# A change to a kernel

A Trainium2 kernel in raw Bass. Each change is traced through the code before it is run; then its result is given, and at the end why.

## The inputs

From the reference program:

~~~python
kernel_name = 'mk_conv_preact_d2_conv_nchw256_r4_b4fd0d'
~~~

The reference program's inputs, by name, type and shape:

~~~text
x: float32 [8, 64, 24, 24]
L0_conv_w_off: float32 [128, 64, 3, 3]
L0_conv_gamma: float32 [64]
L0_conv_beta: float32 [64]
L0_conv_w_pw: float32 [64, 64]
L1_conv_w1: float32 [8, 64]
L1_conv_b1: float32 [8]
L1_conv_w2: float32 [64, 8]
L1_conv_b2: float32 [64]
~~~

## The kernel

This version passes the check below. Parts that the changes do not touch are left out, as marked.

~~~python
import concourse.bass as bass
from concourse import mybir
from contextlib import ExitStack
def deform_conv_then_covariance_attention(nc, x, w_off, gamma, beta, w_pw, w1, b1, w2, b2, out):
    f32 = mybir.dt.float32
    i32 = mybir.dt.int32
    u32 = mybir.dt.uint32
    ALU = mybir.AluOpType
    ACT = mybir.ActivationFunctionType
    AXX = mybir.AxisListType.X
    MAX = bass.bass_isa.ReduceOp.max
    P = 128
    B, C, H, W = x.shape
    HID = w1.shape[0]
    T = B // 2
    PIX = H * W
    HH = H // 2
    Q = HH * W
    GR = W + 4
    GN = GR * GR
    GW = GR * (GR + 1)
    MR, MC = HH + 2, W + 2
    NP = HH // 2
    BANK = 512
    TP = Q // 3
    MAGIC = 1.5 * 2.0 ** 23
# ... lines 27 to 32 left out
    STATS = 6
# ... lines 34 to 38 left out
    with ctx:
        def sb(name, shape, dt=f32):
            return ctx.enter_context(nc.sbuf_tensor(name, shape, dt))
        def sem(name):
            return ctx.enter_context(nc.semaphore(name))
# ... lines 44 to 58 left out
        ident = sb("ident", [P, P])
# ... lines 60 to 71 left out
        iotaq = sb("position", [P, B, Q])
        iotag = sb("map_coordinate", [P, W])
        f_row0 = sb("offset_row_base", [P, 1])
        chan = sb("channel", [P, 1])
        rowcol0 = sb("first_row_col", [P, 2])
# ... lines 77 to 84 left out
        pos = sb("positive_offsets", [P, 2, 2, Q])
        far = sb("largest_abs_offset", [P, B, Q])
        dx = sb("x_differences", [P, 2, MR, MC - 1])
        hrow = sb("rows_at_x", [P, 2, 3, Q])
        mrow = sb("neighbour_row", [P, 2, Q])
        vd = sb("row_difference", [P, Q])
        xd = sb("sampled", [P, B, Q])
        top8 = sb("top8", [P, 8])
        at8 = sb("at8", [P, 8], u32)
        zero = sb("zero", [P, 1])
        count = sb("far_count", [P, 1])
# ... lines 96 to 106 stand in the diff
        gidx = sb("gather_rows", [P, 2], u32)
        slo = sb("slot_offset", [P, 2])
        slm = sb("slot_map", [P, GR, GR])
        tent = sb("slot_tents", [P, 2, W])
        slrow = sb("slot_rows", [P, W])
        slval = sb("slot_value", [P, 1])
        sums = sb("bn_sums", [P, 2, 2])
        mom = sb("bn_moments", [P, 2])
        g2 = sb("bn_channel", [P, 2])
        bnv = sb("bn_scalars", [P, 4])
        xr = sb("relu_out", [P, B, Q])
# ... lines 118 to 124 left out
        xn = sb("centered", [P, B, Q])
# ... lines 126 to 130 left out
        S = sb("ns_s", [P, T, C])
        X = sb("ns_u_and_factor", [P, T, 1 + C])
# ... lines 133 to 138 left out
        yo = sb("result", [P, B, Q])
        gmap_d = nc.dram_tensor("gmap_scratch", [B * C, GN], f32).ap()
        off_d = nc.dram_tensor("offset_scratch", [P * B * Q, 2], f32).ap()
        off_dv = off_d.rearrange("(p b q) k -> p b (q k)", p=P, b=B)
        ps = ctx.enter_context(nc.psum_tensor("ps", [P, 8, BANK], f32))
        pstat = ps[:, 4, :]
# ... lines 145 to 149 left out
        pcov = [ps[:, bank, 0:T // 2 * P].rearrange("p (t c) -> p t c", c=P) for bank in COV_BANK]
        places = pstat[:, 224:224 + Q]
# ... lines 152 to 159 left out
        dve_steps = sem("dve_steps")
        act_steps = sem("act_steps")
        consts = sem("constants_ready")
        positions_ok = sem("positions_ready")
# ... lines 164 to 193 left out
        pool_held = sem("pool_held")
        loop_steps = sem("far_loop_steps")
        late_steps = sem("dve_late_steps")
        slot_put = sem("slot_values_put")
        after_steps = sem("after_rounds_steps")
        far_ok = sem("largest_offsets_ready")
        mask_ok = sem("far_masks_ready")
        places_ps = sem("far_places_in_psum")
        counts_ok = sem("far_images_and_places_counted")
        counts_ps = sem("far_counts_in_psum")
        most_ok = sem("most_far_counts_ready")
        zeroed = sem("far_samples_zeroed")
        sums_ok = sem("bn_sums_ready")
        count_ok = sem("far_count_ready")
        rounds_max_ok = sem("far_count_max_ready")
        rounds_ok = sem("rounds_ready")
# ... lines 210 to 215 stand in the diff
        bn_sd = sem("bn_std_ready")
        bn_ok = sem("bn_scale_ready")
        xr_ok = sem("relu_out_ready")
        pw_ok = sem("pointwise_in_psum")
        x1_stats_ok = sem("x1_statistics_taken")
        x1_early = sem("x1_copied_by_act")
        x1_late = sem("x1_copied_by_dve")
        gn2_mv = sem("gn2_mean_var_ready")
        gn2_ps = sem("gn2_group_in_psum")
        gn2_q = sem("gn2_second_moment_ready")
# ... lines 226 to 250 left out
        class Steps:
            def __init__(self, eng, s, base=0, carrier=None):
                self.eng, self.s, self.base, self.n, self.carrier = eng, s, base, 0, carrier
            def then(self, ins):
                self.n = self.n + 1
                ins.then_inc(self.s, 1)
            def wait(self):
                self.eng.wait_ge(self.s, self.base + self.n)
                if self.carrier is not None:
                    self.eng.sem_inc(self.carrier, 1)
            def link(self, ins):
                self.then(ins)
                self.wait()
        def interior(b, p0, r0, c0):
            return gmap[p0:p0 + C, b, 0:GN].rearrange("p (r k) -> p r k", k=GR)[:, r0:r0 + H, c0:c0 + W]
        def conv_window(image_map, first, pairs):
            win = image_map[:, first:first + 2 * GR * pairs].rearrange("p (m k) -> p m k", k=2 * GR)
            return win[:, :, 0:2 * (GR - 2)].rearrange("p m (a k) -> p m a k", a=2)[:, :, :, 0:W]
        def windows(ap, n, step):
            return bass.AP(ap.tensor, ap.offset, [list(ap.ap[0]), [step, n]] + [list(d) for d in ap.ap[1:]])
        def a_level(g):
            t0, t1 = NS_HALF[g]
            return ps[:, Q_BANK[g], 0:(t1 - t0) * (1 + C)].rearrange("p (t c) -> p t c", c=1 + C)
        def b_level(g):
            t0, t1 = NS_HALF[g]
            return ps[:, S_BANK[g], 0:(t1 - t0) * (1 + C)].rearrange("p (t c) -> p t c", c=1 + C)
        def rows(ap):
# ... lines 278 to 283 stand in the diff
            sp.dma_start(xp_[:, 0, :], x_pair[:, 0, :]).then_inc(x_in[0], 16)
            sp.wait_ge(x_in[0], 16)
            for t in range(1, T):
                sp.dma_start(xp_[:, t, :], x_pair[:, t, :]).then_inc(x_in[t], 16)
            def copy_half_map(b):
                for hh in range(2):
                    first = GR * (1 + HH * hh) + 1
                    sp.dma_start(hmap[C * hh:C * hh + C, b].rearrange("p r k -> p (r k)"),
                                 gmap[0:C, b, first:first + MR * GR]).then_inc(half_map_in[b], 16)
            def save_map(b):
                sp.dma_start(gmap_d[bass.ds(b * C, C), :], gmap[0:C, b, 0:GN]).then_inc(gmap_saved, 16)
# ... lines 295 to 309 left out
            for first, end in OUT_GROUPS:
# ... lines 311 to 313 left out
                for hh in range(2):
                    sp.dma_start(out_half[hh][:, first:end, :],
                                 yo[C * hh:C * hh + C, first:end, :]).then_inc(out_done, 16)
# ... lines 317 to 320 left out
        def _(pool):
            steps = Steps(pool, pool_steps)
            nc.gpsimd.memset(gmap[:, :, 0:2 * GR + 2], 0.0).then_inc(maps_zero, 1)
            nc.gpsimd.memset(gmap[:, :, (H + 1) * GR + 2:GW], 0.0).then_inc(maps_zero, 1)
            nc.gpsimd.memset(windows(gmap[:, :, 3 * GR - 2:3 * GR + 2], H - 1, GR), 0.0).then_inc(maps_zero, 1)
            whole = dict(allow_small_or_imprecise_dtypes=True)
            steps.link(nc.gpsimd.iota(iotaq[:], [[1, B * Q]], base=0, channel_multiplier=0, **whole))
            steps.link(nc.gpsimd.iota(iotag[:], [[1, W]], base=1, channel_multiplier=0, **whole))
            steps.link(nc.gpsimd.iota(f_row0[:], [[0, 1]], base=0, channel_multiplier=B * Q, **whole))
            steps.link(nc.gpsimd.iota(rowcol0[:, 1:2], [[0, 1]], base=1, channel_multiplier=0, **whole))
            for hh in range(2):
                half = slice(C * hh, C * hh + C)
                steps.link(nc.gpsimd.iota(chan[half], [[0, 1]], base=0, channel_multiplier=1, **whole))
                steps.link(nc.gpsimd.iota(rowcol0[half, 0:1], [[0, 1]], base=1 + HH * hh, channel_multiplier=0,
                                          **whole))
            steps.link(nc.gpsimd.iota(weight64[:], [[C, B]], base=0, channel_multiplier=0, **whole))
            pool.sem_inc(positions_ok, 1)
            pool.wait_ge(wpn_zero, 1)
            for hh in range(2):
                half = slice(C * hh, C * hh + C)
                pool.dma_start(wpn[half, half], w_pw).then_inc(small_in, 16)
                pool.dma_start(w1n[:, hh, :], w1).then_inc(small_in, 16)
                pool.dma_start(w2n[half, :], w2).then_inc(small_in, 16)
                pool.dma_start(gb[half, 0:1], gamma.rearrange("(c k) -> c k", k=1)).then_inc(small_in, 16)
                pool.dma_start(gb[half, 1:2], beta.rearrange("(c k) -> c k", k=1)).then_inc(small_in, 16)
                pool.dma_start(b2s[half, :], b2.rearrange("(c k) -> c k", k=1)).then_inc(small_in, 16)
            pool.dma_start(b1s[:], b1.rearrange("(c k) -> c k", k=1)).then_inc(small_in, 16)
# ... lines 348 to 364 stand in the diff
                pool.wait_ge(count_ok, 1)
                nc.gpsimd.partition_all_reduce(rounds_max[:], count[:], P, MAX).then_inc(rounds_max_ok, 1)
# ... lines 367 to 373 stand in the diff
                act.dma_start(wn[C * par:C * par + C, :], w_off_rows[par]).then_inc(w_in, 16)
            def gn1_std(g, t0, t1):
                act.wait_ge(gn1_v, g)
                nc.scalar.activation(v1[:, t0:t1], v1[:, t0:t1], ACT.Sqrt, bias=eps[:]).then_inc(gn1_sd, 1)
            def normalised(b):
                t, src = b // 2, slice(C * (b % 2), C * (b % 2) + C)
                full = xp_[src, t, :].rearrange("p (r k) -> p r k", k=W)
                return full, dict(func=ACT.Identity, bias=nb1[src, t:t + 1], scale=r1[src, t:t + 1])
            def fill_gmap(b):
                if b == 0:
# ... lines 384 to 386 left out
            def left_differences(b, par):
                act.wait_ge(dx_ok, b + 1)
                if b >= 2:
                    act.wait_ge(image_done, b)
                nc.scalar.copy(rows3(hrow[:, par]), windows(dx[:, par, 0:HH, 0:W], 3, MC - 1)).then_inc(left_ok, 1)
                if b >= 2:
                    act.wait_ge(along, 4 * (b - 2) + 4)
                nc.scalar.copy(rows(mrow[:, par]), hmap[:, b, 0:HH, 1:1 + W]).then_inc(above_ok, 1)
            def positive_parts(b, par):
# ... lines 396 to 398 left out
                kq = ps[:, 2 * par:2 * par + 2, 0:Q].rearrange("p a (m k) -> p k a m", k=2)
                nc.scalar.activation(pos[:, par].rearrange("p k (a m) -> p k a m", a=2), kq,
                                     ACT.Relu).then_inc(pos_ok, 1)
            def save_offsets(b, par):
                flat = off[:, b].rearrange("p q k -> p (q k)")
                nc.scalar.copy(flat.rearrange("p (k n) -> p k n", k=2),
                               ps[:, 2 * par:2 * par + 2, 0:Q]).then_inc(off_ok, 1)
            def abs_parts(b, par):
# ... lines 407 to 409 left out
                nc.scalar.activation(ab[:, par], off[:, b].rearrange("p q k -> p k q"), ACT.Abs).then_inc(abs_ok, 1)
            def far_mask(b):
                act.wait_ge(far_ok, b + 1)
                nc.scalar.activation(mask[:, b], far[:, b], ACT.Relu, bias=neg1[:],
                                     accum_out=excess[:, b:b + 1]).then_inc(mask_ok, 1)
# ... lines 415 to 417 left out
            fill_gmap(1)
            act.wait_ge(wtrans, 2)
            nc.scalar.copy(wt[:, 3:6, :].rearrange("p a n -> p (a n)"), ps[:, 6, 0:3 * P]).then_inc(singles_ok, 1)
            for b in range(B):
                if b == 0:
                    left_differences(0, 0)
                    gn1_std(2, 1, T)
                positive_parts(b, b % 2)
                save_offsets(b, b % 2)
                if b == 0:
# ... lines 428 to 456 stand in the diff
                act.wait_ge(x1_stats_ok, b + 1)
                nc.scalar.copy(x1[:, b], ps[:, X1_BANK[b], 0:Q]).then_inc(x1_early, 1)
            def gn2_std(g):
                half = slice(G2 * g, G2 * g + G2)
                act.wait_ge(gn2_vps, g + 1)
                nc.scalar.activation(q3[:, half], var3[:, half], ACT.Sqrt, bias=eps[:]).then_inc(gn2_sd, 1)
            def copy_transposed(b):
                act.wait_ge(xt_ps, b + 1)
                nc.scalar.copy(xt[:, b // 2, :, :, b % 2, :].rearrange("p a h c -> p (a h) c"),
                               ps[0:TP, 5 + b % 2, 0:3 * P].rearrange("p (a c) -> p a c", c=C)).then_inc(xt_ok, 1)
# ... lines 467 to 477 left out
            nc.scalar.activation(snorm[:], tr[:], ACT.Sqrt, scale=1.0 / PIX).then_inc(sn_ok, 1)
            nc.scalar.preload_act_table(ACT.Sigmoid)
            for k in range(ITERS - 1):
                act.wait_ge(q_ps, 2 * k + 2)
                nc.scalar.copy(X[:, T // 2:T], a_level(1)).then_inc(q_ok[1], 1)
                for g, (t0, t1) in enumerate(NS_HALF):
# ... lines 484 to 489 left out
            nc.scalar.activation(hd[:], pstat[0:HID, 256:256 + B].rearrange("p (a n) -> p a n", a=2), ACT.Relu,
                                 bias=b1s[:]).then_inc(hid_ok, 1)
            act.wait_ge(att_ps, 1)
            nc.scalar.activation(att[:].rearrange("p (t par) -> p par t", par=2),
                                 pstat[:, 320:320 + B].rearrange("p (a n) -> p a n", a=2), ACT.Sigmoid,
                                 bias=b2s[:]).then_inc(att_ok, 1)
            act.wait_ge(out_scale_ok, 1)
            for b in range(OUT_SPLIT, B):
                nc.scalar.activation(yo[:, b, :], x1[:, b, :], ACT.Identity, bias=c1[:, b:b + 1],
                                     scale=s1[:, b:b + 1]).then_inc(yo_ok[1], 1)
        @block.tensor
        def _(pe):
            mm = nc.tensor.matmul
            def stay_busy(n, bank):
                for _ in range(n):
                    mm(ps[:, bank, 0:P], ident[:], ident[:], start=True, stop=True)
            def gn1_group(g, t0, t1):
# ... lines 507 to 509 left out
                mm(pstat[:, 2 * t0:2 * t0 + n], pairm[:], rhs, start=True, stop=True).then_inc(gn1_ps, 1)
            pe.wait_ge(ones_ok, 1)
            for n in (2, 2, 2, 2, 1):
                mm(ps[:, 7, 0:n * P], ones[:], windows(ones[:], n, 0), start=True, stop=True)
# ... lines 514 to 518 left out
            def tap_to(rows, bank, at, k):
                return mm(ps[rows, bank, P * at:P * at + P], taps[:, k, :], ident[:], start=True, stop=True)
            lower, upper = slice(0, C), slice(C, P)
            for at, (first, second) in enumerate(((0, 3), (1, 4), (2, 5), (6, 6), (7, 7), (8, 8))):
                tap_to(lower, 5 + at // 3, at % 3, first)
                last = tap_to(upper, 5 + at // 3, at % 3, second)
                if at % 3 == 2:
                    last.then_inc(wtrans, 1)
            def conv(b, par, between=None):
# ... lines 528 to 533 left out
                def tile(par_out, chunk, rows, slot, first, start, stop):
                    out = slice(C * par_out, C * par_out + C)
                    at = first + 2 * GR * (NP * chunk + 1 - par_out)
                    return mm(ps[out, 2 * par + chunk, 0:Q], wt[rows, slot, out], conv_window(gmap[rows, b], at, NP),
# ... lines 538 to 545 left out
                for kx in range(3):
                    for par_out in range(2):
                        for chunk in range(2):
                            last = tile(par_out, chunk, slice(C * chunk, C * chunk + C), 3 + kx,
                                        (2 - chunk) * GR + kx + 2, start=False, stop=(kx == 2))
                last.then_inc(conv_ok, 1)
            conv(0, 0, between=lambda: gn1_group(2, 1, T))
            conv(1, 1)
            for b in range(2, B):
                pe.wait_ge(off_ok, b - 1)
                conv(b, b % 2)
            pe.wait_ge(small_in, 16 * 13)
            nc.tensor.transpose(ps[:, 7, 0:P], wpn[:], ident[:])
            nc.tensor.transpose(ps[:, 7, P:P + HID], w1n[:].rearrange("p a n -> p (a n)"), ident[0:HID, 0:HID])
# ... lines 560 to 573 stand in the diff
            for b in range(B - 2):
                start_x1(b)
            pe.wait_ge(most_ok, 1)
            pe.wait_ge(slot_off_in, 16)
            stay_busy(10, 7)
            pe.wait_ge(bn_mv, 1)
            mm(pstat[:, 32:34], halfm[:], mom[:], start=True, stop=True).then_inc(bn_ps, 1)
            stay_busy(10, 7)
            start_x1(B - 2)
            def pointwise(b):
                pe.wait_ge(xr_ok, b // 2 + 1)
                mm(ps[:, X1_BANK[b], 0:Q], wpt[:], xr[:, b, :], start=False, stop=True).then_inc(pw_ok, 1)
            def gn2_group(g):
                pe.wait_ge(gn2_mv, g + 1)
                rhs = mv3[:, G2 * g:G2 * g + G2, :].rearrange("p b k -> p (b k)")
                for k, mat in enumerate((quadm, quadd, halfm)):
                    at = 64 + 2 * B * k + 2 * G2 * g
                    last = mm(pstat[:, at:at + 2 * G2], mat[:], rhs, start=True, stop=True)
                last.then_inc(gn2_ps, 1)
            def gn2_var(g):
                pe.wait_ge(gn2_q, g + 1)
                half = slice(G2 * g, G2 * g + G2)
                mm(var3[:, half], quadm[:], q3[:, half], start=True, stop=True).then_inc(gn2_vps, 1)
            def transposes(b):
# ... lines 598 to 602 left out
                for k in range(3):
                    last = nc.tensor.transpose(ps[0:TP, 5 + b % 2, P * k:P * k + P],
                                               xn[:, b, TP * k:TP * k + TP], ident[:])
                last.then_inc(xt_ps, 1)
            def covariance(t):
# ... lines 608 to 612 left out
                for k in range(3):
                    for hh in range(2):
                        m = xt[:, t, k, hh].rearrange("p a c -> p (a c)")
                        last = mm(pcov[t // (T // 2)][:, t % (T // 2)], m, m, start=(k == 0 and hh == 0), stop=(k == 2 and hh == 1))
                last.then_inc(cov_ps, 1)
# ... lines 618 to 636 left out
            def products(g, out, left, right):
                t0, t1 = NS_HALF[g]
                for t in range(t0, t1):
                    for par in range(2):
                        h = slice(C * par, C * par + C)
                        last = mm(out[h, t - t0], left[h, t], right[h, t], start=True, stop=True)
                return last
# ... lines 644 to 647 left out
            mm(pstat[:, 192:192 + B], ones[:], dg[:], start=True, stop=True).then_inc(tr_ps, 1)
# ... lines 649 to 665 left out
            for t in range(T):
                for par in range(2):
                    h = slice(C * par, C * par + C)
                    last = mm(pstat[h, 216 + t:217 + t], factor[h, t], X[h, t, 0:1], start=True, stop=True)
            last.then_inc(vec_ps, 1)
            pe.wait_ge(vec_ok, 1)
            mm(pstat[0:HID, 256:256 + B], w1t[:], vv[:].rearrange("p a n -> p (a n)"), start=True,
               stop=True).then_inc(hid_ps, 1)
            pe.wait_ge(hid_ok, 1)
            mm(pstat[:, 320:320 + B], w2t[:], hd[:].rearrange("p a n -> p (a n)"), start=True,
               stop=True).then_inc(att_ps, 1)
        @block.vector
        def _(dve):
            v = nc.vector
            steps = Steps(dve, dve_steps)
            link, then, wait = steps.link, steps.then, steps.wait
            v.memset(ones[:], 1.0).then_inc(ones_ok, 1)
            for j in range(32):
                last = v.memset(lane[:, j:j + 1], float(j))
            then(last)
            v.memset(eps[:], EPS)
            then(v.memset(ident[:], 0.0))
            wait()
            link(v.transpose(lanet[:], lane[:]))
            for q in range(0, P, 32):
                blk = slice(q, q + 32)
                last = v.tensor_tensor(ident[blk, blk], lane[blk], lanet[blk], ALU.is_equal)
            last.then_inc(consts, 1)
            def later_constants():
# ... lines 695 to 697 left out
                v.memset(zero[:], 0.0)
                v.memset(neg1[:], -1.0).then_inc(image_done, 1)
            def over(m, k):
                g = m[:].rearrange("p (g k) -> p g k", k=k)
                return [g[:, :, j:j + 1].broadcast_to([P, P // k, k]) for j in range(k)]
            dve.wait_ge(consts, 1)
            v.tensor_tensor(pairm[:].rearrange("p (g k) -> p g k", k=2), *over(ident, 2), ALU.add).then_inc(mats, 1)
            def late_constants():
                idh = ident[:].rearrange("p (h c) -> p h c", h=2)
                h0, h1 = (idh[:, j:j + 1, :].broadcast_to([P, 2, C]) for j in range(2))
                then(v.tensor_tensor(halfm[:].rearrange("p (h c) -> p h c", h=2), h0, h1, ALU.add))
                link(v.tensor_tensor(id64[:], ident[:, 0:C], ident[:, C:P], ALU.add))
                link(v.tensor_tensor(quadm[:].rearrange("p (g k) -> p g k", k=2), *over(halfm, 2), ALU.add))
                then(v.tensor_scalar(halfm[:], halfm[:], 0.5, None, ALU.mult))
                then(v.tensor_scalar(id15[:], id64[:], 1.5, None, ALU.mult))
                link(v.tensor_scalar(quadm[:], quadm[:], 0.25, None, ALU.mult))
                v.tensor_tensor(halfd[:], ident[:], halfm[:], ALU.subtract)
                then(v.tensor_tensor(quadd[:], ident[:], quadm[:], ALU.subtract))
            def gn1_mean_var(t0, t1):
                for t in range(t0, t1):
                    dve.wait_ge(x_in[t], 16)
                    for k in range(2):
                        then(v.bn_stats(st1[:, t, k, :], xp_[:, t, Q * k:Q * k + Q]))
                wait()
                for t in range(t0, t1):
                    last = v.bn_aggr(mv1[:, t, :], st1[:, t].rearrange("p a n -> p (a n)"))
                last.then_inc(gn1_mv, 1)
            def gn1_scale(g, t0, t1):
# ... lines 726 to 728 left out
                link(v.scalar_tensor_tensor(dev, view[:, :, 0], -0.5, mv1[:, t0:t1, 0], ALU.mult, ALU.add))
                link(v.tensor_tensor(dev, dev, dev, ALU.mult))
                v.scalar_tensor_tensor(v1[:, t0:t1], view[:, :, 1], 0.5, dev, ALU.mult, ALU.add).then_inc(gn1_v, 1)
# ... lines 732 to 739 left out
            v.tensor_scalar(interior(0, C, 1, 2), xp_[0:C, 0, :].rearrange("p (r k) -> p r k", k=W), r1[0:C, 0:1],
                            nb1[0:C, 0:1], ALU.mult, ALU.add).then_inc(first_shift_ok, 1)
            dve.wait_ge(wtrans, 1)
            v.tensor_copy(wt[:, 0:3, :].rearrange("p a n -> p (a n)"), ps[:, 5, 0:3 * P]).then_inc(pairs_ok, 1)
            later_constants()
            gn1_mean_var(1, T)
            def differences(b, par):
                dve.wait_ge(half_map_in[b], 32)
                v.tensor_tensor(dx[:, par], hmap[:, b, :, 1:MC], hmap[:, b, :, 0:MC - 1],
                                ALU.subtract).then_inc(dx_ok, 1)
            def image_step(b, par, ahead=True, current=True, before=True, between=None):
# ... lines 751 to 755 left out
                def largest_offset():
                    dve.wait_ge(abs_ok, b + 1)
                    v.tensor_tensor(far[:, b], ab[:, par, 0], ab[:, par, 1], ALU.max).then_inc(far_ok, 1)
                if current and b:
                    largest_offset()
                if before:
                    dve.wait_ge(along, 4 * b)
                    v.tensor_tensor(vd[:], g[:, 0], g[:, 1], ALU.subtract).then_inc(across, 1)
                if current:
                    dve.wait_ge(left_ok, b + 1)
                    dve.wait_ge(pos_ok, b + 1)
                    right = windows(dx[:, par, 0:HH, 1:1 + W], 3, MC - 1)
                    v.copy_predicated(rows3(h), windows(rows(pos[:, par, 1, :]), 3, 0).bitcast(i32),
# ... lines 769 to 774 left out
                if current:
                    dve.wait_ge(along, 4 * b + 1)
                    v.copy_predicated(h[:, 0], pos[:, par, 0, :].bitcast(i32), h[:, 2]).then_inc(chosen, 1)
                    dve.wait_ge(above_ok, b + 1)
                    v.copy_predicated(rows(mrow[:, par]), rows(pos[:, par, 0, :]).bitcast(i32),
                                      hmap[:, b, 2:2 + HH, 1:1 + W]).then_inc(chosen, 1)
                    dve.wait_ge(chosen, 2 * b + 1)
                    dve.wait_ge(off_ok, b + 1)
                    v.tensor_tensor(h[:, 0:2], h[:, 0:2], windows(off[:, b, :, 1], 2, 0), ALU.mult).then_inc(along, 1)
                if before:
                    dve.wait_ge(across, 2 * b)
                    v.tensor_tensor(xd[:, b - 1], vd[:], g[:, 1], ALU.add).then_inc(image_done, 1)
                if current:
                    dve.wait_ge(along, 4 * b + 2)
                    v.tensor_tensor(rows(h[:, 1]), rows(h[:, 1]), hmap[:, b, 1:1 + HH, 1:1 + W],
                                    ALU.add).then_inc(along, 1)
                    dve.wait_ge(chosen, 2 * b + 2)
# ... lines 792 to 813 stand in the diff
            late_constants()
            image_step(0, 0, ahead=False, before=False)
            for b in range(1, B - 1):
                image_step(b, b % 2)
# ... lines 818 to 824 stand in the diff
            iotaf = iotaq[:].rearrange("p b q -> p (b q)")
            at, row, col, img, rr = (sl[:, j:j + 1] for j in range(5))
            def find_slot(steps):
                link, then = steps.link, steps.then
                for dst, by, mark in ((row, W, then), (img, Q, link)):
                    mark(v.tensor_scalar(dst, at, 1.0 / by, 0.5 / by - 0.5, ALU.mult, ALU.add))
                for dst, mark in ((row, then), (img, link)):
                    mark(v.tensor_scalar(dst, dst, MAGIC, MAGIC, ALU.add, ALU.subtract))
                v.tensor_tensor(gidx[:, 0:1], at, f_row0[:], ALU.add)
                v.scalar_tensor_tensor(gidx[:, 1:2], img, float(C), chan[:], ALU.mult, ALU.add).then_inc(rows_ok, 1)
                then(v.tensor_scalar(maskf, iotaf, at, None, ALU.is_equal))
# ... lines 836 to 842 stand in the diff
                link(v.tensor_scalar(slr[:], slr[:], 0.0, float(H + 1), ALU.max, ALU.min))
                for k in range(2):
                    last = v.tensor_scalar(tent[:, k, :], iotag[:], slr[:, k:k + 1], None, ALU.subtract)
                link(last)
                tf = tent[:].rearrange("p k n -> p (k n)")
                link(v.scalar_tensor_tensor(tf, tf, -1.0, tf, ALU.mult, ALU.max))
                link(v.tensor_scalar(tf, tf, 1.0, 0.0, ALU.subtract, ALU.min))
                dve.wait_ge(slot_map_in, 16 * n)
# ... lines 851 to 873 stand in the diff
                dve.wait_ge(rounds_max_ok, 1)
                v.tensor_copy(mosti[:], rounds_max[:]).then_inc(rounds_ok, 1)
                dve.wait_ge(rounds_ok, 1)
                rounds = v.value_load(mosti[0:1, :])
                with v.Fori(0, rounds) as n:
                    PER = 21
                    again = Steps(dve, loop_steps, n * PER, carrier=dve_held)
                    again.link(v.max(top8[:], farf))
                    again.link(v.max_index(at8[:], top8[:], farf))
                    again.link(v.tensor_copy(at, at8[:, 0:1]))
                    find_slot(again)
                    again.then(v.copy_predicated(farf, maskf.bitcast(i32), neg1[:].broadcast_to([P, B * Q])))
# ... lines 886 to 915 stand in the diff
            def gn2_mean_var(g):
                dve.wait_ge(x1_stats_ok, G2 * g + G2)
                for b in range(G2 * g, G2 * g + G2):
                    last = v.bn_aggr(mv3[:, b], st3[:, b])
                last.then_inc(gn2_mv, 1)
            def gn2_second(g):
                half = slice(G2 * g, G2 * g + G2)
                dve.wait_ge(gn2_ps, g + 1)
                link(v.tensor_copy(g3[:, :, half, :], stat3[:, :, half, :]))
                link(v.tensor_tensor(q3[:, half], g3[:, 1, half, 0], g3[:, 1, half, 0], ALU.mult))
                v.tensor_tensor(q3[:, half], q3[:, half], mv3[:, half, 1], ALU.add).then_inc(gn2_q, 1)
            def center(g):
# ... lines 928 to 931 left out
                for b in range(G2 * g, G2 * g + G2):
# ... lines 933 to 935 left out
                    else:
                        src = ps[:, X1_BANK[b], 0:Q]
                    v.tensor_scalar(xn[:, b], src, r3[:, b:b + 1], nc3[:, b:b + 1], ALU.mult,
                                    ALU.add).then_inc(xn_ok, 1)
            def copy_x1(b):
                v.tensor_copy(x1[:, b], ps[:, X1_BANK[b], 0:Q]).then_inc(x1_late, 1)
# ... lines 942 to 956 left out
            link(v.tensor_tensor(dg[:], mv3[:, :, 0], g3[:, 2, :, 0], ALU.subtract))
            link(v.tensor_tensor(dg[:], dg[:], dg[:], ALU.mult))
            link(v.tensor_tensor(dg[:], dg[:], mv3[:, :, 1], ALU.add))
# ... lines 960 to 962 left out
            for par in range(2):
                h = slice(C * par, C * par + C)
                trace = pstat[h, 192:192 + B].rearrange("p (t a) -> p a t", a=2)[:, par]
                link(v.tensor_scalar(tr[h], trace, float(Q), None, ALU.mult))
            v.reciprocal(rtr[:], tr[:]).then_inc(rtr_ok, 1)
            dve.wait_ge(rtr_ok, 1)
            for g, (t0, t1) in enumerate(NS_HALF):
                dve.wait_ge(cov_ps, t1)
                for par in range(2):
                    h = slice(C * par, C * par + C)
                    last = v.tensor_tensor(S[h, t0:t1], pcov[g][h, :, h],
                                           rtr[h, t0:t1].unsqueeze(2).broadcast_to([C, t1 - t0, C]), ALU.mult)
                link(last)
                v.scalar_tensor_tensor(X[:, t0:t1, 1:1 + C], S[:, t0:t1], -0.5, windows(id15[:], t1 - t0, 0), ALU.mult,
                                       ALU.add).then_inc(t_ok, 1)
            for k in range(ITERS - 1):
# ... lines 979 to 981 left out
                for g, (t0, t1) in enumerate(NS_HALF):
                    dve.wait_ge(s_ps, 2 * k + g + 1)
                    v.scalar_tensor_tensor(X[:, t0:t1, 1:1 + C], b_level(g)[:, :, 1:1 + C], -0.5,
                                           windows(id15[:], t1 - t0, 0), ALU.mult, ALU.add).then_inc(t_ok, 1)
# ... lines 986 to 989 left out
            for par in range(2):
                h = slice(C * par, C * par + C)
                last = v.scalar_tensor_tensor(vv[h, par, :], pstat[h, 216:216 + T], 1.0 / C, snorm[h], ALU.mult,
                                              ALU.mult)
            last.then_inc(vec_ok, 1)
# ... lines 995 to 997 left out
            v.tensor_scalar(s1[:], ar[:], 1.0, None, ALU.add)
            v.scalar_tensor_tensor(c1[:], g3[:, 0, :, 0], -1.0, ar[:], ALU.mult, ALU.mult).then_inc(out_scale_ok, 1)
            dve.wait_ge(out_scale_ok, 1)
            for b in range(OUT_SPLIT):
                v.tensor_scalar(yo[:, b], x1[:, b], s1[:, b:b + 1], c1[:, b:b + 1], ALU.mult,
                                ALU.add).then_inc(yo_ok[0], 1)
# ... lines 1004 to 1006 left out
def kernel(**inputs):
# ... lines 1008 to 1017 left out
    for i, (shape, dtype) in enumerate(_OUTS):
# ... lines 1019 to 1023 left out
~~~

## The check

Each version is built for the chip and then run in the instruction-level simulator with its race detector on. The run must end, and the outputs must be finite and agree with the reference within bounds. A version can fail by a data race, a semaphore race, a deadlock, NaN or inf, wrong values, a read of memory that it has not written, or a refusal by the build. The simulator fills memory that was never written with NaN and refuses most reads of bytes that still belong to an earlier tile. The race detector takes semaphore waits and drains, with what follows from them, as order. Queue order serves between TensorE's matmuls and transposes, except in the row-tile case below; on another engine it does not order a compute instruction's write after an earlier compute instruction's read, whatever the distance. It also counts as data races, when nothing orders them, two engines on one PSUM bank and 32-partition quadrant, reads included; two matmuls from different row tiles of one tiling mode into one bank and quadrant; and two Pool instructions in which different Q7 cores both read or both write the same 16 partitions, the cores being counted from each operand's start partition. A wait on an engine's compute instruction covers its earlier compute instructions. Most reads of SBUF or PSUM bytes last written under another tensor's name are refused, padding included.

## Change 1, to the kernel above

~~~diff
--- before.py
+++ after.py
@@ -96,11 +96,16 @@
         most = sb("far_images_and_places_max", [1, 1])
         rounds_max = sb("rounds_max", [P, 1])
         mosti = sb("rounds_max_int", [P, 1], i32)
+        signs = sb("image_excess_signs", [P, B])
         excess = sb("image_excess", [P, B])
         weight64 = sb("image_times_channels", [P, B])
-        counts = sb("far_images_and_places", [P, 2])
+        counts = sb("far_images_and_places", [P, 3])
         spare = sb("spare", [P, Q])
         found = sb("found", [P, 8])
+        slp = sb("first_slot_place", [P, 4])
+        slrc = sb("first_slot_row_col", [P, 2])
+        stent = sb("first_slot_tents", [P, 2, W])
+        sw = sb("first_slot_weights", [P, H, W])
         mask = sb("slot_mask", [P, B, Q])
         sl = sb("slot_scalars", [P, 8])
         slr = sb("slot_row_col", [P, 2])
@@ -210,6 +215,8 @@
         rows_ok = sem("gather_rows_ready")
         slot_map_in = sem("slot_map_in")
         slot_off_in = sem("slot_offset_in")
+        slot_rc_ok = sem("first_slot_row_col_ready")
+        tents_ok = sem("first_slot_tents_ready")
         bn_mv = sem("bn_moments_ready")
         bn_ps = sem("bn_channel_in_psum")
         bn_v = sem("bn_var_ready")
@@ -278,6 +285,7 @@
             return ap.rearrange("p (r k) -> p r k", k=W)
         def rows3(ap):
             return ap.rearrange("p d (r k) -> p d r k", k=W)
+        chans, place, in_seven, at_seven, at_first, code = (found[:, j:j + 1] for j in range(6))
         block = ctx.enter_context(nc.Block())
         @block.sync
         def _(sp):
@@ -348,17 +356,30 @@
             pool.wait_ge(conv_ok, B - 1)
             for hh in range(2):
                 pool.dma_start(xh[C * hh:C * hh + C], x_half[hh]).then_inc(xh_in, 16)
-            def gather(n):
-                pool.wait_ge(rows_ok, n)
-                if not isinstance(n, int):
-                    pool.sem_inc(pool_held, 1)
+            def gather_map():
+                nc.gpsimd.indirect_dma_start(slm[:].rearrange("p r k -> p (r k)"), None, gmap_d,
+                                             bass.IndirectOffsetOnAxis(gidx[:, 1:2], 0)).then_inc(slot_map_in, 16)
+            def gather_offset():
                 nc.gpsimd.indirect_dma_start(slo[:], None, off_d, bass.IndirectOffsetOnAxis(gidx[:, 0:1], 0)
                                              ).then_inc(slot_off_in, 16)
-                nc.gpsimd.indirect_dma_start(slm[:].rearrange("p r k -> p (r k)"), None, gmap_d,
-                                             bass.IndirectOffsetOnAxis(gidx[:, 1:2], 0)).then_inc(slot_map_in, 16)
             pool.wait_ge(gmap_saved, 16 * B)
+            pool.wait_ge(rows_ok, 1)
+            gather_map()
             pool.wait_ge(off_saved, 16 * B)
-            gather(1)
+            pool.wait_ge(rows_ok, 2)
+            gather_offset()
+            g = nc.gpsimd
+            ch, at, q, row = (slp[:, j:j + 1] for j in range(4))
+            steps.then(g.tensor_scalar(ch, in_seven, chans, -float(Q) / C, ALU.max, ALU.mult))
+            steps.link(g.tensor_scalar(at, at_seven, at_first, None, ALU.max))
+            steps.link(g.tensor_scalar(q, ch, at, None, ALU.add))
+            steps.link(g.tensor_scalar(row, q, 1.0 / W, 0.5 / W - 0.5, ALU.mult, ALU.add))
+            steps.link(g.tensor_scalar(slrc[:, 0:1], row, MAGIC, MAGIC, ALU.add, ALU.subtract))
+            steps.link(g.tensor_scalar(slrc[:, 1:2], slrc[:, 0:1], -float(W), q, ALU.mult, ALU.add))
+            steps.link(g.tensor_tensor(slrc[:], slrc[:], rowcol0[:], ALU.add))
+            pool.wait_ge(slot_off_in, 16)
+            steps.link(g.tensor_tensor(slrc[:], slrc[:], slo[:], ALU.add))
+            g.tensor_scalar(slrc[:], slrc[:], 0.0, float(H + 1), ALU.max, ALU.min).then_inc(slot_rc_ok, 1)
             pool.wait_ge(most_ok, 1)
             more = nc.gpsimd.value_load(most[0:1, :].bitcast(i32))
             with nc.gpsimd.If(more > TWO_BITS):
@@ -367,7 +388,10 @@
                 pool.wait_ge(rounds_ok, 1)
                 rounds = nc.gpsimd.value_load(mosti[0:1, :])
                 with nc.gpsimd.Fori(0, rounds) as n:
-                    gather(n + 2)
+                    pool.wait_ge(rows_ok, n + 3)
+                    pool.sem_inc(pool_held, 1)
+                    gather_map()
+                    gather_offset()
         @block.scalar
         def _(act):
             for par in range(2):
@@ -428,29 +452,42 @@
                     act.wait_ge(gn1_ok, 2)
                     fill_gmap(2)
                 abs_parts(b, b % 2)
-                if b:
+                if b == B - 1:
+                    far_mask(b - 1)
+                    left_differences(b, b % 2)
+                elif b:
                     left_differences(b, b % 2)
                     far_mask(b - 1)
                 if b + 3 < B:
                     fill_gmap(b + 3)
+            far_mask(B - 1)
+            act.wait_ge(mask_ok, B)
+            nc.scalar.activation(signs[:], excess[:], ACT.Sign, accum_out=counts[:, 0:1])
             act.wait_ge(wtrans, 3)
             nc.scalar.copy(wpt[:], ps[:, 7, 0:P])
             nc.scalar.copy(w1t[:], ps[:, 7, P:P + HID])
             nc.scalar.copy(w2t[:], ps[0:HID, 7, 2 * P:3 * P]).then_inc(wready, 1)
-            far_mask(B - 1)
-            act.wait_ge(mask_ok, B)
-            nc.scalar.activation(found[:], excess[:], ACT.Sign, accum_out=counts[:, 0:1])
             act.wait_ge(places_ps, 1)
-            nc.scalar.activation(xr[:, 0], places, ACT.Sign, accum_out=counts[:, 1:2]).then_inc(counts_ok, 1)
-            for g, (b0, b1) in enumerate(((0, STATS), (STATS, B))):
+            nc.scalar.activation(xr[:, 0], places, ACT.Sign, accum_out=counts[:, 1:2])
+            nc.scalar.activation(xr[:, 1], mask[:, B - 1], ACT.Sign, accum_out=counts[:, 2:3]).then_inc(counts_ok, 1)
+            def sum_of_squares(g, b0, b1):
                 act.wait_ge(zeroed, g + 1)
-                nc.scalar.activation(xr[:, b0:b1], xd[:, b0:b1], ACT.Identity, accum_out=sums[:, g, 0:1])
-                nc.scalar.activation(xn[:, b0:b1], xd[:, b0:b1], ACT.Square, accum_out=sums[:, g, 1:2]).then_inc(sums_ok, 1)
+                nc.scalar.activation(xn[:, b0:b1], xd[:, b0:b1], ACT.Square,
+                                     accum_out=sums[:, g, 1:2]).then_inc(sums_ok, 1)
+            sum_of_squares(0, 0, STATS)
+            act.wait_ge(positions_ok, 1)
+            act.wait_ge(slot_rc_ok, 1)
+            for k in range(2):
+                last = nc.scalar.activation(stent[:, k], iotag[:], ACT.Abs, bias=slrc[:, k:k + 1], scale=-1.0)
+            last.then_inc(act_steps, 1)
+            act.wait_ge(act_steps, 1)
+            nc.scalar.activation(stent[:], stent[:], ACT.Relu, bias=1.0, scale=-1.0).then_inc(tents_ok, 1)
+            sum_of_squares(1, STATS, B)
             act.wait_ge(bn_v, 1)
             nc.scalar.activation(bnv[:, 0:1], bnv[:, 0:1], ACT.Sqrt, bias=eps[:], scale=-1.0).then_inc(bn_sd, 1)
             act.wait_ge(bn_ok, 1)
             for b in range(0, B, 2):
-                act.wait_ge(slot_put, min(b // 2 + 1, 3))
+                act.wait_ge(slot_put, b // 2 + 2)
                 nc.scalar.activation(xr[:, b:b + 2, :], xd[:, b:b + 2, :], ACT.Relu, bias=bnv[:, 3:4],
                                      scale=bnv[:, 1:2]).then_inc(xr_ok, 1)
             def copy_x1(b):
@@ -560,14 +597,14 @@
             nc.tensor.transpose(ps[0:HID, 7, 2 * P:3 * P], w2n[:], ident[:]).then_inc(wtrans, 1)
             def start_x1(b):
                 mm(ps[:, X1_BANK[b], 0:Q], ident[:], xh[:, b, :], start=True, stop=False)
-            for b in range(B):
+            for b in range(B - 1):
                 pe.wait_ge(mask_ok, b + 1)
-                last = mm(places, ident[:], mask[:, b, :], start=(b == 0), stop=(b == B - 1))
+                last = mm(places, ident[:], mask[:, b, :], start=(b == 0), stop=(b == B - 2))
             last.then_inc(places_ps, 1)
             pe.wait_ge(wready, 1)
             pe.wait_ge(counts_ok, 1)
-            for k in range(2):
-                last = mm(ps[0:1, 7, 0:P], counts[:, k:k + 1], ident[:], start=(k == 0), stop=(k == 1))
+            for k in range(3):
+                last = mm(ps[0:1, 7, 0:P], counts[:, k:k + 1], ident[:], start=(k == 0), stop=(k == 2))
             last.then_inc(counts_ps, 1)
             pe.wait_ge(xh_in, 32)
             pe.wait_ge(off_ok, B)
@@ -792,22 +829,26 @@
                     v.tensor_tensor(h[:, 0], h[:, 0], mrow[:, par], ALU.add).then_inc(along, 1)
                 if b == 0:
                     largest_offset()
-            def zero_far(b0, b1):
-                v.copy_predicated(xd[:, b0:b1].rearrange("p b q -> p (b q)"),
-                                  mask[:, b0:b1].rearrange("p b q -> p (b q)").bitcast(i32),
-                                  zero[:].broadcast_to([P, (b1 - b0) * Q])).then_inc(zeroed, 1)
-            chans, place, bases, rest, q_at, q_row = (found[:, j:j + 1] for j in range(6))
+            def zero_far(g, b0, b1):
+                v.scalar_tensor_tensor(xd[:, b0:b1], mask[:, b0:b1], 0.0, xd[:, b0:b1], ALU.is_equal, ALU.mult,
+                                       accum_out=sums[:, g, 0:1]).then_inc(zeroed, 1)
             def locate_slot():
                 dve.wait_ge(positions_ok, 1)
+                dve.wait_ge(far_ok, B)
+                then(v.scalar_tensor_tensor(spare[:], far[:, B - 1], 1.0, iotaq[:, B - 1], ALU.is_gt, ALU.mult,
+                                            accum_out=code))
                 dve.wait_ge(places_ps, 1)
-                dve.wait_ge(counts_ok, 1)
-                then(v.scalar_tensor_tensor(top8[:], excess[:], 0.0, weight64[:], ALU.is_gt, ALU.mult, accum_out=chans))
-                link(v.scalar_tensor_tensor(spare[:], places, 0.0, iotaq[:, 0, :], ALU.is_gt, ALU.mult, accum_out=place))
-                v.scalar_tensor_tensor(gidx[:, 1:2], chans, float(C * (B - 1)), chan[:], ALU.min, ALU.add)
-                then(v.tensor_scalar(bases, chans, float(C * (B - 1)), float(Q) / C, ALU.min, ALU.mult))
-                link(v.scalar_tensor_tensor(rest, place, float(Q - 1), f_row0[:], ALU.min, ALU.add))
-                v.tensor_tensor(gidx[:, 0:1], bases, rest, ALU.add).then_inc(rows_ok, 1)
-                zero_far(0, STATS)
+                then(v.scalar_tensor_tensor(top8[:, 0:B - 1], excess[:, 0:B - 1], 0.0, weight64[:, 0:B - 1], ALU.is_gt,
+                                            ALU.mult, accum_out=chans))
+                link(v.scalar_tensor_tensor(yo[:, 0], places, 0.0, iotaq[:, 0], ALU.is_gt, ALU.mult, accum_out=place))
+                then(v.tensor_scalar(in_seven, code, 0.0, float(C * (B - 1)), ALU.is_gt, ALU.mult))
+                then(v.tensor_scalar(chans, chans, float(C * (B - 1)), None, ALU.min))
+                link(v.tensor_scalar(place, place, float(Q - 1), None, ALU.min))
+                v.scalar_tensor_tensor(gidx[:, 1:2], in_seven, chans, chan[:], ALU.max, ALU.add).then_inc(rows_ok, 1)
+                then(v.tensor_scalar(at_seven, code, float(B * Q - 1), None, ALU.min))
+                link(v.scalar_tensor_tensor(at_first, chans, float(Q) / C, place, ALU.mult, ALU.add))
+                v.scalar_tensor_tensor(gidx[:, 0:1], at_seven, at_first, f_row0[:], ALU.max, ALU.add).then_inc(rows_ok, 1)
+                zero_far(0, 0, STATS)
             differences(0, 0)
             gn1_scale(2, 1, T)
             differences(1, 1)
@@ -818,7 +859,8 @@
             image_step(B - 1, 1, ahead=False, between=locate_slot)
             image_step(B, 0, ahead=False, current=False)
             dve.wait_ge(image_done, B + 1)
-            zero_far(STATS, B)
+            dve.wait_ge(mask_ok, B)
+            zero_far(1, STATS, B)
             xdf = xd[:].rearrange("p b q -> p (b q)")
             farf = far[:].rearrange("p b q -> p (b q)")
             maskf = mask[:].rearrange("p b q -> p (b q)")
@@ -836,7 +878,7 @@
                 then(v.scalar_tensor_tensor(slr[:, 0:1], img, -float(HH), row, ALU.mult, ALU.add))
                 link(v.scalar_tensor_tensor(slr[:, 1:2], row, -float(W), at, ALU.mult, ALU.add))
                 link(v.tensor_tensor(slr[:], slr[:], rowcol0[:], ALU.add))
-            def sample_slot(n, steps, weight=1.0):
+            def sample_slot(n, steps):
                 link = steps.link
                 dve.wait_ge(slot_off_in, 16 * n)
                 link(v.tensor_tensor(slr[:], slr[:], slo[:], ALU.add))
@@ -851,23 +893,17 @@
                 inner = slm[:, 2:2 + H, 2:2 + W]
                 link(v.tensor_tensor(inner, inner, tent[:, 1:2, :].broadcast_to([P, H, W]), ALU.mult))
                 link(v.reduce_sum(slrow[:], inner, AXX))
-                link(v.scalar_tensor_tensor(spare[:, 0:W], slrow[:], weight, tent[:, 0, :], ALU.mult, ALU.mult,
+                link(v.scalar_tensor_tensor(spare[:, 0:W], slrow[:], 1.0, tent[:, 0, :], ALU.mult, ALU.mult,
                                             accum_out=slval[:]))
             dve.wait_ge(counts_ps, 1)
             v.reduce_max(most[:], ps[0:1, 7, 0:P], AXX).then_inc(most_ok, 1)
-            link(v.tensor_scalar(q_at, place, float(Q - 1), None, ALU.min))
-            link(v.tensor_scalar(q_row, q_at, 1.0 / W, 0.5 / W - 0.5, ALU.mult, ALU.add))
-            link(v.tensor_scalar(q_row, q_row, MAGIC, MAGIC, ALU.add, ALU.subtract))
-            v.tensor_copy(slr[:, 0:1], q_row)
-            link(v.scalar_tensor_tensor(slr[:, 1:2], q_row, -float(W), q_at, ALU.mult, ALU.add))
-            link(v.tensor_tensor(slr[:], slr[:], rowcol0[:], ALU.add))
-            dve.wait_ge(sums_ok, 2)
-            then(v.tensor_tensor(mom[:], sums[:, 0], sums[:, 1], ALU.add))
-            sample_slot(1, steps, counts[:, 0:1])
             dve.wait_ge(most_ok, 1)
             more = v.value_load(most[0:1, :].bitcast(i32))
             with v.If(more > TWO_BITS):
                 first = Steps(dve, after_steps)
+                dve.wait_ge(slot_map_in, 16)
+                dve.wait_ge(slot_rc_ok, 1)
+                dve.wait_ge(sums_ok, 2)
                 yof = yo[:].rearrange("p b q -> p (b q)")
                 first.link(v.tensor_scalar(yof, farf, 1.0, None, ALU.is_gt))
                 v.reduce_sum(count[:], yof, AXX).then_inc(count_ok, 1)
@@ -886,30 +922,40 @@
                     sample_slot(n + 2, again)
                     again.link(v.copy_predicated(xdf, maskf.bitcast(i32), slval[:].broadcast_to([P, B * Q])))
                     assert again.n == PER, again.n
-                first.then(v.scalar_tensor_tensor(yof, xdf, 1.0, xdf, ALU.mult, ALU.mult, accum_out=count[:]))
-                first.link(v.reduce_sum(slr[:, 0:1], xdf, AXX))
-                first.then(v.tensor_tensor(mom[:, 0:1], slr[:, 0:1], slval[:], ALU.subtract))
-                first.link(v.tensor_tensor(slr[:, 1:2], slval[:], slval[:], ALU.mult))
-                first.link(v.tensor_tensor(mom[:, 1:2], count[:], slr[:, 1:2], ALU.subtract))
+                first.then(v.memset(maskf, 0.0))
+                first.then(v.memset(counts[:, 0:1], 0.0))
+                first.then(v.memset(sums[:, 1], 0.0))
+                first.then(v.reduce_sum(sums[:, 0, 0:1], xdf, AXX))
+                first.link(v.scalar_tensor_tensor(yof, xdf, 1.0, xdf, ALU.mult, ALU.mult, accum_out=sums[:, 0, 1:2]))
             late = Steps(dve, late_steps)
             link, then, wait = late.link, late.then, late.wait
+            dve.wait_ge(tents_ok, 1)
+            link(v.tensor_tensor(sw[:], stent[:, 0, :].unsqueeze(2).broadcast_to([P, H, W]),
+                                 stent[:, 1:2, :].broadcast_to([P, H, W]), ALU.mult))
+            dve.wait_ge(sums_ok, 2)
+            then(v.tensor_tensor(mom[:], sums[:, 0], sums[:, 1], ALU.add))
+            dve.wait_ge(slot_map_in, 16)
+            dve.wait_ge(counts_ok, 1)
+            link(v.scalar_tensor_tensor(rows(yo[:, 0:2].rearrange("p b q -> p (b q)")), slm[:, 2:2 + H, 2:2 + W],
+                                        counts[:, 0:1], sw[:], ALU.mult, ALU.mult, accum_out=slval[:]))
             v.tensor_tensor(mom[:, 0:1], mom[:, 0:1], slval[:], ALU.add)
             v.scalar_tensor_tensor(mom[:, 1:2], slval[:], slval[:], mom[:, 1:2], ALU.mult, ALU.add).then_inc(bn_mv, 1)
             def put_slot(b0, b1):
                 v.copy_predicated(xd[:, b0:b1].rearrange("p b q -> p (b q)"),
                                   mask[:, b0:b1].rearrange("p b q -> p (b q)").bitcast(i32),
                                   slval[:].broadcast_to([P, (b1 - b0) * Q])).then_inc(slot_put, 1)
-            put_slot(0, 2)
+            put_slot(0, 1)
             dve.wait_ge(bn_ps, 1)
             link(v.tensor_scalar(g2[:], pstat[:, 32:34], -1.0 / (B * Q), None, ALU.mult))
             v.scalar_tensor_tensor(bnv[:, 0:1], g2[:, 0:1], g2[:, 0:1], g2[:, 1:2], ALU.mult,
                                    ALU.add).then_inc(bn_v, 1)
-            put_slot(2, 4)
+            put_slot(1, 2)
             dve.wait_ge(bn_sd, 1)
             link(v.reciprocal(bnv[:, 1:2], bnv[:, 0:1]))
             link(v.tensor_tensor(bnv[:, 1:2], bnv[:, 1:2], gb[:, 0:1], ALU.mult))
             v.scalar_tensor_tensor(bnv[:, 3:4], g2[:, 0:1], bnv[:, 1:2], gb[:, 1:2], ALU.mult, ALU.add).then_inc(bn_ok, 1)
-            put_slot(4, B)
+            for b in range(2, B, 2):
+                put_slot(b, b + 2)
             def x1_stats(b):
                 dve.wait_ge(pw_ok, b + 1)
                 v.bn_stats(st3[:, b, :], ps[:, X1_BANK[b], 0:Q]).then_inc(x1_stats_ok, 1)
~~~

### Trace

1. Hunks in order.
- Allocations: new `signs`, `slp`, `slrc`, `stent`, `sw`; `counts` grows to [P, 3]; semaphores `slot_rc_ok`, `tents_ok`.
- `chans, place, in_seven, at_seven, at_first, code` become `found` columns 0..5.
- Pool: gather split by `rows_ok` 1 and 2; new arithmetic on `slp`, `slrc`; the loop waits `n + 3`.
- ACT: `far_mask` moved; Sign into `signs`, `xr[:, 0]`, `xr[:, 1]`; Square only; tents; `slot_put` waits.
- PE: `places` (bank 4) over B-1 masks; three count matmuls into bank 7.
- DVE: `zero_far` accumulates `sums[:, g, 0:1]`; `locate_slot` rewritten; wait `mask_ok`; `If` body; late `sw`, `slval`; five `put_slot`.

2. Sizes. `found[:]` of [P, 8] was the Sign output of `excess` [P, B], so B = 8. The split `slice(C, P)` gives C = 64. The SBUF total cannot be formed, because the allocations are partly left out.

3. PSUM bank 4. `places = pstat[:, 224:224 + Q]` with `pstat = ps[:, 4, :]` covers all 128 partitions, so all four quadrants. Readers after the change:
- ACT: `act.wait_ge(places_ps, 1)`, then `activation(xr[:, 0], places, ACT.Sign, accum_out=counts[:, 1:2])`.
- DVE: `dve.wait_ge(places_ps, 1)`, then `scalar_tensor_tensor(yo[:, 0], places, 0.0, iotaq[:, 0], ...)`.

Before the change, `locate_slot` held `dve.wait_ge(counts_ok, 1)`, and `counts_ok` was raised by the ACT read of `places`. The diff removes that wait. Does another chain order the two reads?

4. DVE read after ACT read? The DVE waits in `locate_slot` are `positions_ok`, `far_ok`, `places_ps`; none comes from ACT directly. `places_ps` follows `pe.wait_ge(mask_ok, 7)`, raised by `far_mask(6)`, which ACT issues well before its `places` read.
In `image_step(7)` the ACT-raised semaphores are `abs_ok`, `left_ok`, `pos_ok`, `above_ok`, `off_ok` at 8. All come from inside the ACT image loop, which ends before `act.wait_ge(places_ps, 1)`.
After its loop ACT raises `mask_ok` (8) and `wready` ahead of the `places` read, then `counts_ok` on the Sign of `mask[:, B - 1]` just after it. DVE waits `counts_ok` only in the late section, and `counts_ps` only after `zero_far(1, ...)`. Both follow `locate_slot`, which runs inside `image_step(B - 1, ...)`.
The position of the `between` call is left out (lines 751 to 755 or 769 to 774); no guess is made at it.

5. ACT read after DVE read? ACT waits ahead of its read:
- `far_ok` ≥ 8 in `far_mask(7)`. `largest_offset()` raises it, and `locate_slot` itself opens with `dve.wait_ge(far_ok, B)`, so that increment precedes the DVE read.
- `mask_ok` ≥ 8, ACT's own.
- `wtrans` ≥ 3, PE transposes issued before the `places` matmuls.
- `places_ps` ≥ 1, the same event that releases DVE.

`left_differences(7)` waits `dx_ok` 8, `image_done` 7 and `along` 24. `image_done` counts 1 from `later_constants` plus one per `image_step(1..)`, so 7 arrives in `image_step(6)`. `along` 24 ends image 5's chain. `dx_ok` 8 belongs to image 7's differences, which `image_step(7)` needs before `left_ok`, and that step runs with `ahead=False`. All of these precede `locate_slot`.
The first ACT wait on something after the DVE read is `act.wait_ge(zeroed, 1)`, which stands after ACT's read.

6. Neither direction holds. Two engines read bank 4, quadrants 0..3, ordered only behind the PE write. The Trainium skill, "PSUM — Partial Sum Buffer", states that a ScalarE read with a VectorE read on one bank and quadrant collides, even at disjoint columns. The check counts such a pair as a data race, reads included. The lack of order belongs to the semaphore graph, so it does not depend on timing.

7. Second suspicion, `mask`. `zero_far(0, 0, 6)` reads `mask[:, 0:6]`; `places_ps` covers `mask_ok` 7, which closes it. `excess[:, 0:7]` is covered by the same chain. `zero_far(1, 6, 8)` reads `mask[:, 7]` behind the new `dve.wait_ge(mask_ok, B)`. ACT's Sign on `mask[:, 7]` is behind `act.wait_ge(mask_ok, B)`. DVE's writes to `maskf` in the `If` follow `counts_ps`, which follows `counts_ok`.

8. `xd[:, 0:6]` in `zero_far(0)`. ACT's Square waits `zeroed` 1 and 2 for g = 0, 1. DVE writes `sums[:, g, 0:1]` and ACT writes `sums[:, g, 1:2]`, which are distinct bytes. DVE reads them after `sums_ok` 2 and after linked waits that cover its own accumulations. `put_slot` writes `xd` after `sums_ok` 2. No gap here.

9. `rows_ok`. `locate_slot` raises it to 1 (`gidx[:, 1:2]`) and to 2 (`gidx[:, 0:1]`). Pool waits 1, then 2. In the loop `find_slot` gives 3 at n = 0 and 4 at n = 1, and pool waits `n + 3`. `slot_map_in` and `slot_off_in` reach 16·(n+2), matching `sample_slot(n + 2, ...)`. The rewrite of `gidx` and `slo` in the loop follows `slot_map_in` 16 and `slot_rc_ok` 1. The counts agree.

10. Pool arithmetic. It reads `found` columns after `rows_ok` 2; `at_first` was linked before that increment, so all columns are covered. The operands are SBUF only and start at partition 0, so each core stays on its own 16 partitions. `steps.then` for `ch` is covered by the next `link`. Whether the builder accepts a pointer-scalar `tensor_scalar` with max and mult on GpSimd, the Trainium skill does not say. That is an open chance of refusal. The same holds for `bias=1.0` as a float on the Relu activation.

11. Tents and `sw`. `stent` is written after `slot_rc_ok`. The Relu follows `act.wait_ge(act_steps, 1)`; other uses of `act_steps` may lie in omitted lines, so that value cannot be confirmed. `sw` waits `tents_ok`. `yo[:, 0:2]` holds 2Q = H·W elements and matches `sw` [P, H, W]. That write follows linked waits after `yo[:, 0]` in `locate_slot`.

12. `slot_put`. The calls (0,1), (1,2), (2,4), (4,6), (6,8) give values 1..5. ACT waits 2, 3, 4, 5 for b = 0, 2, 4, 6, each covering its pair. The largest wait, 5, is reached.

13. Deadlock. `places_ps` needs `far_mask(6)`, which waits only `far_ok` 7 and now precedes `left_differences(7)`. `slot_rc_ok` needs `rows_ok` 2, `off_saved` and the gather, none of which depends on ACT's later waits. `sum_of_squares(1)` waits `zeroed` 2, which needs `mask_ok` 8, raised earlier. No cycle appears in the printed lines.

14. Weighing. The unordered ACT and DVE reads of `places` in bank 4 follow from printed lines and sit on the main path, outside the `If`, on every schedule. A build refusal of the GpSimd scalar ops would come earlier but rests on unknown builder behaviour. Value errors would show only at the end of the run. The forecast is a data race on PSUM bank 4.

Verdict before the run: it fails with a data race (chance of passing: 7 in 100).

### Result

The version failed with a data race.

~~~text
PsumBankConflict: PSUM bank conflict (core 0): Activation READ(ps) and the earlier DVE READ(ps) both use PSUM bank 4, partitions 0-31, and nothing orders them: the earlier instruction is DVE instruction #160 and engine Activation is only synchronized with DVE instructions through #154.
Prior Instruction I-1236 : DVE TensorScalarPtr out=[dt.float32@result_set:[[2304, 128], [1, 288]], dt.float32@found_set+1:[[8, 128], [1, 1]]] in=[dt.float32@ps_set+2272:[[4096, 128], [1, 288]], 0, dt.float32@position_set:[[2304, 128], [1, 288]]] op0=AluOpType.is_gt reverse0=False op1=AluOpType.mult reverse1=False apply_transpose=False is_tensor_scalar_addr=False is_scalar_tensor_tensor=True is_tensor_tensor_scan=False negate_second_output=False  update:S[dve_steps]++1
Current Instruction I-350 : ACT Activation wait:S[far_places_in_psum]>=1 out=[dt.float32@relu_out_set:[[2304, 128], [1, 288]], dt.float32@far_images_and_places_set+1:[[3, 128], [1, 1]]] in=[dt.float32@ps_set+2272:[[4096, 128], [1, 288]], 0, 1, 0] func=ActivationFunctionType.Sign 
~~~

## Trying a fix

Steps 3 to 6 found it: DVE instruction #160 reads `places` with `iotaq[:, 0]`, while ACT's Sign waits only `places_ps` and knows DVE through #154. A repair must order one read. `rows_ok` 1 follows the linked DVE read and leaves `locate_slot` free of `counts_ok`.

~~~diff
--- before.py
+++ after.py
@@ -469,4 +469,5 @@
             nc.scalar.copy(w2t[:], ps[0:HID, 7, 2 * P:3 * P]).then_inc(wready, 1)
             act.wait_ge(places_ps, 1)
+            act.wait_ge(rows_ok, 1)
             nc.scalar.activation(xr[:, 0], places, ACT.Sign, accum_out=counts[:, 1:2])
             nc.scalar.activation(xr[:, 1], mask[:, B - 1], ACT.Sign, accum_out=counts[:, 2:3]).then_inc(counts_ok, 1)
~~~

The DVE read of `places` is linked before the instruction that raises `rows_ok` to 1, so ACT now reads bank 4 after it. No cycle shows: `locate_slot` needs `far_ok`, `places_ps` and `positions_ok`, all independent of ACT's later work, and later `rows_ok` increments follow the counted one. What may still surface is a fault hidden behind the first: the count of `act_steps`, which may be used in left-out lines, or wrong values. Chance of passing: 80 in 100.

The patched version passed the check.

The run confirms that one added wait orders the two reads of `places`; the patched version was not run on a chip. The patch cures the fault and keeps `locate_slot` free of `counts_ok`. It gives up the overlap of ACT's read with DVE's work up to the first `rows_ok` increment. Restoring `dve.wait_ge(counts_ok, 1)` in `locate_slot` is another place to mend, at the price of holding DVE for ACT.

## Why change 1 failed

The deciding rule comes from the Trainium skill, "PSUM — Partial Sum Buffer": two engines may not access one bank and 32-partition quadrant at once, read against read included. Both reads also stand in the original kernel. There `dve.wait_ge(counts_ok, 1)` held DVE until ACT's read was done, and the change removed that wait.

On a chip, reads that overlap raise a collision error with status 1004, and colliding readers mostly get wrong data, by that page (not run on a chip here).

The trace in hindsight. The forecast was right. Step 3 spotted the removed wait; steps 4 to 6 found no chain in either direction, which decided it. Steps 4 and 5 rested partly on left-out lines, such as the place of the `between` call; the message confirms for ACT's read that those lines give no order. Step 10's doubts are settled: the build accepted the GpSimd `tensor_scalar` forms and `bias=1.0`. Step 11's doubt over `act_steps` and step 13's deadlock check are settled for the simulator, since the patched version keeps those lines and passed. The trace named no second fault, and the run showed none.

To carry over. When a change removes a wait ahead of a PSUM read or write, list every engine that touches that bank and quadrant and look for a semaphore chain between each pair. Two readers on different engines are not ordered against each other merely because the same TensorE semaphore releases both.
